# Moving the store of the mixer block's result from the SP queue to the ACT queue in the edge-score phase

A Trainium2 kernel in raw Bass, reviewed for correctness before it was run.

## The reference

~~~python
import numpy as np
import jax
import jax.numpy as jnp
def _softmax(x, axis=-1):
    return jax.nn.softmax(x, axis=axis)
def _gelu(x):
    return jax.nn.gelu(x, approximate=True)
def _silu(x):
    return jax.nn.silu(x)
def _sigmoid(x):
    return jax.nn.sigmoid(x)
def _layernorm(x, axis=-1, eps=1e-05):
    m = jnp.mean(x, axis=axis, keepdims=True)
    v = jnp.var(x, axis=axis, keepdims=True)
    return (x - m) / jnp.sqrt(v + eps)
def _scatter_add(tgt, idx, src, axis=0):
    return tgt.at[idx].add(src)
def _segment_sum(src, seg, n):
    return jax.ops.segment_sum(src, seg, n)
kernel_name = 'mk_gps_d1_gnn_r8_869160'
def setup_inputs(seed: int=0):
    np.random.seed(seed)
    _w = jnp.asarray
    def _rec_inputs():
        import jax
        import jax.numpy as jnp
        _gk = jax.random.key(seed)
        x = -8.776e-05 + 1 * jax.random.normal(jax.random.fold_in(_gk, 1), (6250, 256), jnp.float32)
        src = jax.random.randint(jax.random.fold_in(_gk, 2), (100000,), 0, 6250, jnp.int32)
        dst = jnp.minimum((6250 * jax.random.uniform(jax.random.fold_in(_gk, 3), (100000,)) ** 2.0).astype(jnp.int32), 49999)
        _o = jnp.argsort(dst, stable=True)
        src = src[_o]
        dst = dst[_o]
        edge_attr_64 = 0.000279952 + 1.00013 * jax.random.normal(jax.random.fold_in(_gk, 11), (100000, 64), jnp.float32)
        return (x, src, dst, edge_attr_64)
    x, src, dst, edge_attr_64 = _rec_inputs()
    def _L0_gnn_setup():
        import jax, jax.numpy as jnp
        import numpy as np
        N, E = (2500, 40000)
        IN_CH, EDGE_DIM = (256, 64)
        HEADS, OUT_CH = (8, 32)
        HC = HEADS * OUT_CH
        key = jax.random.key(seed)
        ks = jax.random.split(key, 12)
        s_in = 1.0 / np.sqrt(IN_CH)
        s_e = 1.0 / np.sqrt(EDGE_DIM)
        return {'x': jax.random.normal(ks[0], (N, IN_CH), dtype=jnp.float32), 'edge_index': jax.random.randint(ks[1], (2, E), 0, N, dtype=jnp.int64), 'edge_attr': jax.random.normal(ks[2], (E, EDGE_DIM), dtype=jnp.float32), 'Wq': jax.random.uniform(ks[3], (HC, IN_CH), jnp.float32, -s_in, s_in), 'bq': jnp.zeros((HC,), jnp.float32), 'Wk': jax.random.uniform(ks[4], (HC, IN_CH), jnp.float32, -s_in, s_in), 'bk': jnp.zeros((HC,), jnp.float32), 'Wv': jax.random.uniform(ks[5], (HC, IN_CH), jnp.float32, -s_in, s_in), 'bv': jnp.zeros((HC,), jnp.float32), 'We': jax.random.uniform(ks[6], (HC, EDGE_DIM), jnp.float32, -s_e, s_e), 'Wskip': jax.random.uniform(ks[7], (HC, IN_CH), jnp.float32, -s_in, s_in), 'bskip': jnp.zeros((HC,), jnp.float32)}
    _L0_gnn_all = _L0_gnn_setup()
    _L0_gnn_in = {k: v for k, v in _L0_gnn_all.items() if k in ('Wq', 'bq', 'Wk', 'bk', 'Wv', 'bv', 'We', 'Wskip', 'bskip')}
    del _L0_gnn_all
    def _L0_mix_setup():
        import jax, jax.numpy as jnp
        import numpy as np
        D_MODEL = 256
        NHEAD = 8
        D_HEAD = D_MODEL // NHEAD
        DIM_FF = 1024
        B, L = (4, 2048)
        LN_EPS = 1e-05
        def _layernorm(x, g, b):
            mu = jnp.mean(x, axis=-1, keepdims=True)
            var = jnp.mean((x - mu) ** 2, axis=-1, keepdims=True)
            return (x - mu) * jax.lax.rsqrt(var + LN_EPS) * g + b
        def _phi(x):
            return jnp.where(x > 0, x + 1.0, jnp.exp(x))
        key = jax.random.key(seed)
        ks = jax.random.split(key, 16)
        s_in = 1.0 / np.sqrt(D_MODEL)
        s_ff = 1.0 / np.sqrt(DIM_FF)
        inp = {'x': jax.random.normal(ks[0], (B, L, D_MODEL), dtype=jnp.float32), 'Wq': jax.random.normal(ks[1], (D_MODEL, D_MODEL), dtype=jnp.float32) * s_in, 'bq': jnp.zeros((D_MODEL,), jnp.float32), 'Wk': jax.random.normal(ks[2], (D_MODEL, D_MODEL), dtype=jnp.float32) * s_in, 'bk': jnp.zeros((D_MODEL,), jnp.float32), 'Wv': jax.random.normal(ks[3], (D_MODEL, D_MODEL), dtype=jnp.float32) * s_in, 'bv': jnp.zeros((D_MODEL,), jnp.float32), 'Wo': jax.random.normal(ks[4], (D_MODEL, D_MODEL), dtype=jnp.float32) * s_in, 'bo': jnp.zeros((D_MODEL,), jnp.float32), 'W1': jax.random.normal(ks[5], (D_MODEL, DIM_FF), dtype=jnp.float32) * s_in, 'b1': jnp.zeros((DIM_FF,), jnp.float32), 'W2': jax.random.normal(ks[6], (DIM_FF, D_MODEL), dtype=jnp.float32) * s_ff, 'b2': jnp.zeros((D_MODEL,), jnp.float32), 'ln1_g': jnp.ones((D_MODEL,), jnp.float32), 'ln1_b': jnp.zeros((D_MODEL,), jnp.float32), 'ln2_g': jnp.ones((D_MODEL,), jnp.float32), 'ln2_b': jnp.zeros((D_MODEL,), jnp.float32)}
        return inp
    _L0_mix_all = _L0_mix_setup()
    _L0_mix_in = {k: v for k, v in _L0_mix_all.items() if k in ('Wq', 'bq', 'Wk', 'bk', 'Wv', 'bv', 'Wo', 'bo', 'W1', 'b1', 'W2', 'b2', 'ln1_g', 'ln1_b', 'ln2_g', 'ln2_b')}
    del _L0_mix_all
    def _L0_ffn_setup():
        import jax, jax.numpy as jnp
        import numpy as np
        BN_EPS = 0.001
        def _bn(h, g, b, m, v):
            return g * (h - m) * jax.lax.rsqrt(v + BN_EPS) + b
        key = jax.random.key(seed)
        ks = jax.random.split(key, 8)
        B, F, Df = (256, 64, 256)
        E, H, D = (8, 256, 256)
        s1 = 1.0 / np.sqrt(Df)
        s2 = 1.0 / np.sqrt(H)
        return {'x': jax.random.normal(ks[0], (B, F, Df), jnp.float32), 'Wr': jax.random.normal(ks[1], (Df, E), jnp.float32) * s1, 'br': jnp.zeros((E,), jnp.float32), 'W1': jax.random.normal(ks[2], (E, Df, H), jnp.float32) * s1, 'b1': jnp.zeros((E, H), jnp.float32), 'g1': jnp.ones((E, H), jnp.float32), 'be1': jnp.zeros((E, H), jnp.float32), 'm1': jnp.zeros((E, H), jnp.float32), 'v1': jnp.ones((E, H), jnp.float32), 'W2': jax.random.normal(ks[3], (E, H, H), jnp.float32) * s2, 'b2': jnp.zeros((E, H), jnp.float32), 'g2': jnp.ones((E, H), jnp.float32), 'be2': jnp.zeros((E, H), jnp.float32), 'm2': jnp.zeros((E, H), jnp.float32), 'v2': jnp.ones((E, H), jnp.float32), 'Wo': jax.random.normal(ks[4], (E, H, D), jnp.float32) * s2, 'bo': jnp.zeros((E, D), jnp.float32)}
    _L0_ffn_all = _L0_ffn_setup()
    _L0_ffn_in = {k: v for k, v in _L0_ffn_all.items() if k in ('Wr', 'br', 'W1', 'b1', 'g1', 'be1', 'm1', 'v1', 'W2', 'b2', 'g2', 'be2', 'm2', 'v2', 'Wo', 'bo')}
    del _L0_ffn_all
    return {'x': x, 'src': src, 'dst': dst, 'edge_attr_64': edge_attr_64, 'L0_gnn_Wq': _L0_gnn_in['Wq'], 'L0_gnn_bq': _L0_gnn_in['bq'], 'L0_gnn_Wk': _L0_gnn_in['Wk'], 'L0_gnn_bk': _L0_gnn_in['bk'], 'L0_gnn_Wv': _L0_gnn_in['Wv'], 'L0_gnn_bv': _L0_gnn_in['bv'], 'L0_gnn_We': _L0_gnn_in['We'], 'L0_gnn_Wskip': _L0_gnn_in['Wskip'], 'L0_gnn_bskip': _L0_gnn_in['bskip'], 'L0_mix_Wq': _L0_mix_in['Wq'], 'L0_mix_bq': _L0_mix_in['bq'], 'L0_mix_Wk': _L0_mix_in['Wk'], 'L0_mix_bk': _L0_mix_in['bk'], 'L0_mix_Wv': _L0_mix_in['Wv'], 'L0_mix_bv': _L0_mix_in['bv'], 'L0_mix_Wo': _L0_mix_in['Wo'], 'L0_mix_bo': _L0_mix_in['bo'], 'L0_mix_W1': _L0_mix_in['W1'], 'L0_mix_b1': _L0_mix_in['b1'], 'L0_mix_W2': _L0_mix_in['W2'], 'L0_mix_b2': _L0_mix_in['b2'], 'L0_mix_ln1_g': _L0_mix_in['ln1_g'], 'L0_mix_ln1_b': _L0_mix_in['ln1_b'], 'L0_mix_ln2_g': _L0_mix_in['ln2_g'], 'L0_mix_ln2_b': _L0_mix_in['ln2_b'], 'L0_ffn_Wr': _L0_ffn_in['Wr'], 'L0_ffn_br': _L0_ffn_in['br'], 'L0_ffn_W1': _L0_ffn_in['W1'], 'L0_ffn_b1': _L0_ffn_in['b1'], 'L0_ffn_g1': _L0_ffn_in['g1'], 'L0_ffn_be1': _L0_ffn_in['be1'], 'L0_ffn_m1': _L0_ffn_in['m1'], 'L0_ffn_v1': _L0_ffn_in['v1'], 'L0_ffn_W2': _L0_ffn_in['W2'], 'L0_ffn_b2': _L0_ffn_in['b2'], 'L0_ffn_g2': _L0_ffn_in['g2'], 'L0_ffn_be2': _L0_ffn_in['be2'], 'L0_ffn_m2': _L0_ffn_in['m2'], 'L0_ffn_v2': _L0_ffn_in['v2'], 'L0_ffn_Wo': _L0_ffn_in['Wo'], 'L0_ffn_bo': _L0_ffn_in['bo']}
def reference(x, src, dst, edge_attr_64, L0_gnn_Wq, L0_gnn_bq, L0_gnn_Wk, L0_gnn_bk, L0_gnn_Wv, L0_gnn_bv, L0_gnn_We, L0_gnn_Wskip, L0_gnn_bskip, L0_mix_Wq, L0_mix_bq, L0_mix_Wk, L0_mix_bk, L0_mix_Wv, L0_mix_bv, L0_mix_Wo, L0_mix_bo, L0_mix_W1, L0_mix_b1, L0_mix_W2, L0_mix_b2, L0_mix_ln1_g, L0_mix_ln1_b, L0_mix_ln2_g, L0_mix_ln2_b, L0_ffn_Wr, L0_ffn_br, L0_ffn_W1, L0_ffn_b1, L0_ffn_g1, L0_ffn_be1, L0_ffn_m1, L0_ffn_v1, L0_ffn_W2, L0_ffn_b2, L0_ffn_g2, L0_ffn_be2, L0_ffn_m2, L0_ffn_v2, L0_ffn_Wo, L0_ffn_bo):
    import jax
    import jax.numpy as jnp
    def _L0_gnn_ref(x, edge_index, edge_attr, Wq, bq, Wk, bk, Wv, bv, We, Wskip, bskip):
        import jax, jax.numpy as jnp
        import numpy as np
        N, E = (2500, 40000)
        IN_CH, EDGE_DIM = (256, 64)
        HEADS, OUT_CH = (8, 32)
        HC = HEADS * OUT_CH
        n = x.shape[0]
        src, dst = (edge_index[0], edge_index[1])
        q = (x @ Wq.T + bq).reshape(n, HEADS, OUT_CH)
        k = (x @ Wk.T + bk).reshape(n, HEADS, OUT_CH)
        v = (x @ Wv.T + bv).reshape(n, HEADS, OUT_CH)
        e = (edge_attr @ We.T).reshape(-1, HEADS, OUT_CH)
        k_e = k[src] + e
        v_e = v[src] + e
        alpha = jnp.einsum('ehc,ehc->eh', q[dst], k_e) / jnp.sqrt(jnp.float32(OUT_CH))
        m = jax.ops.segment_max(alpha, dst, num_segments=n)
        m = jnp.where(jnp.isfinite(m), m, 0.0)
        p = jnp.exp(alpha - m[dst])
        s = jax.ops.segment_sum(p, dst, num_segments=n)
        w = p / (s[dst] + 1e-16)
        out = jax.ops.segment_sum(v_e * w[:, :, None], dst, num_segments=n)
        out = out.reshape(n, HC) + (x @ Wskip.T + bskip)
        return out
    def _L0_mix_ref(x, Wq, bq, Wk, bk, Wv, bv, Wo, bo, W1, b1, W2, b2, ln1_g, ln1_b, ln2_g, ln2_b):
        import jax, jax.numpy as jnp
        import numpy as np
        D_MODEL = 256
        NHEAD = 8
        D_HEAD = D_MODEL // NHEAD
        DIM_FF = 1024
        B, L = (4, 2048)
        LN_EPS = 1e-05
        def _layernorm(x, g, b):
            mu = jnp.mean(x, axis=-1, keepdims=True)
            var = jnp.mean((x - mu) ** 2, axis=-1, keepdims=True)
            return (x - mu) * jax.lax.rsqrt(var + LN_EPS) * g + b
        def _phi(x):
            return jnp.where(x > 0, x + 1.0, jnp.exp(x))
        Bq, Lq, _ = x.shape
        q = (x @ Wq + bq).reshape(Bq, Lq, NHEAD, D_HEAD)
        k = (x @ Wk + bk).reshape(Bq, Lq, NHEAD, D_HEAD)
        v = (x @ Wv + bv).reshape(Bq, Lq, NHEAD, D_HEAD)
        q_phi = _phi(q)
        k_phi = _phi(k)
        kv = jnp.einsum('blhd,blhe->bhde', k_phi, v)
        k_sum = k_phi.sum(axis=1)
        z = 1.0 / (jnp.einsum('blhd,bhd->blh', q_phi, k_sum) + 1e-06)
        out = jnp.einsum('blhd,bhde,blh->blhe', q_phi, kv, z)
        out = out.reshape(Bq, Lq, D_MODEL) @ Wo + bo
        x = _layernorm(x + out, ln1_g, ln1_b)
        ff = jax.nn.relu(x @ W1 + b1) @ W2 + b2
        x = _layernorm(x + ff, ln2_g, ln2_b)
        return x
    def _L0_ffn_ref(x, Wr, br, W1, b1, g1, be1, m1, v1, W2, b2, g2, be2, m2, v2, Wo, bo):
        import jax, jax.numpy as jnp
        import numpy as np
        BN_EPS = 0.001
        def _bn(h, g, b, m, v):
            return g * (h - m) * jax.lax.rsqrt(v + BN_EPS) + b
        feat = jnp.mean(x, axis=0)
        w = jax.nn.softmax(feat @ Wr + br, axis=-1)
        h = jnp.einsum('bfd,edh->bfeh', x, W1) + b1
        h = jax.nn.relu(_bn(h, g1, be1, m1, v1))
        h = jnp.einsum('bfeh,ehk->bfek', h, W2) + b2
        h = jax.nn.relu(_bn(h, g2, be2, m2, v2))
        y = jnp.einsum('bfeh,ehd->bfed', h, Wo) + bo
        return jnp.einsum('bfed,fe->bfd', y, w)
    edge_index = jnp.stack([src, dst])
    xn = _layernorm(x, axis=-1)
    x = x + _L0_gnn_ref(xn, edge_index, edge_attr_64, L0_gnn_Wq, L0_gnn_bq, L0_gnn_Wk, L0_gnn_bk, L0_gnn_Wv, L0_gnn_bv, L0_gnn_We, L0_gnn_Wskip, L0_gnn_bskip) + _L0_mix_ref(xn[None], L0_mix_Wq, L0_mix_bq, L0_mix_Wk, L0_mix_bk, L0_mix_Wv, L0_mix_bv, L0_mix_Wo, L0_mix_bo, L0_mix_W1, L0_mix_b1, L0_mix_W2, L0_mix_b2, L0_mix_ln1_g, L0_mix_ln1_b, L0_mix_ln2_g, L0_mix_ln2_b)[0]
    x = x + _L0_ffn_ref(_layernorm(x, axis=-1)[None], L0_ffn_Wr, L0_ffn_br, L0_ffn_W1, L0_ffn_b1, L0_ffn_g1, L0_ffn_be1, L0_ffn_m1, L0_ffn_v1, L0_ffn_W2, L0_ffn_b2, L0_ffn_g2, L0_ffn_be2, L0_ffn_m2, L0_ffn_v2, L0_ffn_Wo, L0_ffn_bo)[0]
    return x
_drawn_inputs = setup_inputs
def setup_inputs(seed=0):
    import zlib
    import numpy as np
    out = dict(_drawn_inputs(seed))
    spreads = {'L0_gnn_bq': (0.0, 0.753),
     'L0_gnn_bk': (0.0, 0.8),
     'L0_gnn_bv': (0.0, 0.1),
     'L0_gnn_bskip': (0.0, 0.1),
     'L0_mix_bq': (0.0, 0.8),
     'L0_mix_bk': (0.0, 0.8),
     'L0_mix_bv': (0.0, 0.1),
     'L0_mix_bo': (0.0, 0.1),
     'L0_mix_b1': (0.0, 0.275),
     'L0_mix_b2': (0.0, 0.1),
     'L0_mix_ln1_g': (1.0, 0.2),
     'L0_mix_ln1_b': (0.0, 0.1),
     'L0_mix_ln2_g': (1.0, 0.2),
     'L0_mix_ln2_b': (0.0, 0.1),
     'L0_ffn_br': (0.0, 0.459),
     'L0_ffn_b1': (0.0, 0.636),
     'L0_ffn_g1': (1.0, 0.6),
     'L0_ffn_be1': (0.0, 0.656),
     'L0_ffn_m1': (0.0, 0.638),
     'L0_ffn_v1': (1.0, 0.6),
     'L0_ffn_b2': (0.0, 0.457),
     'L0_ffn_g2': (1.0, 0.587),
     'L0_ffn_be2': (0.0, 0.484),
     'L0_ffn_m2': (0.0, 0.469),
     'L0_ffn_v2': (1.0, 0.6),
     'L0_ffn_bo': (0.0, 0.34)}
    factors = {'L0_mix_Wq': 8.0, 'L0_mix_Wk': 8.0, 'L0_mix_Wv': 8.0}
    for name, (base, spread) in spreads.items():
        noise = np.random.default_rng([zlib.crc32(name.encode()), seed]).standard_normal(out[name].shape)
        drawn = base * np.exp(spread * noise) if base else spread * noise
        out[name] = jnp.asarray(drawn.astype(out[name].dtype))
    for name, factor in factors.items():
        out[name] = (out[name] * factor).astype(out[name].dtype)
    return out
~~~

## The kernel before

This version passed the check below.

Parts that the change does not touch are left out, as marked.

~~~python
from contextlib import ExitStack
import numpy as np
import concourse.bass as bass
from concourse import mybir
F32 = mybir.dt.float32
I32 = mybir.dt.int32
F32R = mybir.dt.float32r
ALU = mybir.AluOpType
ACT = mybir.ActivationFunctionType
AX = mybir.AxisListType.X
N, E_, D, ED = 6250, 100000, 256, 64
H, C = 8, 32
T = 125
NT, ET = N // T, E_ // T
BN = 2 * T
NB = N // BN
FF = 1024
NX = 8
LN_EPS, BN_EPS, Z_EPS, S_EPS = 1e-5, 1e-3, 1e-6, 1e-16
EP, E2 = ET // 2, 2 * T
SB = 18
STEPS = NB * SB
SU = 6
SI = STEPS // SU
assert STEPS >= EP + NT - 1 and SB % SU == 0
RK, R, RA, RP = 9, 6, 3, 6
CH = 16
CE = E_ // CH
CT = ET // CH
RW = H + 2
PV = D + H
LAGD = 3
LAGW = LAGD + 3
LAGQ = 5
LAGP = 2
AHEAD_UP = 4
AHEAD_LOW = LAGQ + 3
LAG = 2
KV = 128 + H // 2
LAGS = 4
WALK = STEPS + LAGQ + SU
BIG = 1.0e30
SCALE = float(C) ** -0.5
R_GNN, R_MKV, R_BO, R_B2, R_G1, R_E1, R_G2, R_E2, R_BR = 0, 1024, 1536, 1792, 2048, 2304, 2560, 2816, 3072
ROWS = 3080
C_BQ, C_B1, C_G1, C_E1, C_FF = 0, 2, 10, 12, 14
COLS = C_FF + 10 * 16
# ... lines 48 to 61 left out
def build(nc, a, out):
    ctx = ExitStack()
    with ctx:
        def sb(name, shape, dt=F32):
            return ctx.enter_context(nc.sbuf_tensor(name, shape, dt))
        def sem(name):
            return ctx.enter_context(nc.semaphore(name))
        def dram(name, shape, dt=F32):
            return nc.dram_tensor(name, shape, dt).ap()
        k_tab, v_tab = dram("k_tab", (N, D)), dram("v_tab", (N, D))
        xn_d, xnt_d = dram("xn_d", (N, D)), dram("xnt_d", (2, 128, N))
        skip_d, res_d = dram("skip_d", (N, D)), dram("res_d", (N, D))
        walk_d, jb_d = dram("walk_d", (3, STEPS), I32), dram("jb_d", (SI, SU))
        fence_d = dram("fence_d", (4, 128))
        region_x = sb("region_x", [128, NT * PV])
        early = ExitStack()
        with early:
            weights = early.enter_context(nc.sbuf_tensor("weights", [128, 12288], F32))
            region_r = early.enter_context(nc.sbuf_tensor("region_r", [128, ET * (RW + 2) + ROWS], F32))
            region_s = early.enter_context(nc.sbuf_tensor("region_s", [128, 11400], F32))
# ... lines 82 to 163 left out
        my = carve(None, 2, 2, D, parts=T)
        mout = sb("mout", [T, 2, D])
        mx2 = sb("mx2", [T, 2, D])
        rec_tail = rec[:, :, :].rearrange("p e m -> p (e m)")[:, ET * H:ET * RW]
# ... lines 168 to 208 left out
        psum = ctx.enter_context(nc.psum_tensor("psum", [128, 8, 512], F32))
# ... lines 210 to 221 left out
        m_nd, m_an, m_att, m_at, m_o, m_x1 = sem("m_nd"), sem("m_an"), sem("m_att"), sem("m_at"), sem("m_o"), sem("m_x1")
        m_t, m_tc, m_h, m_hr, m_y, m_outr = sem("m_t"), sem("m_tc"), sem("m_h"), sem("m_hr"), sem("m_y"), sem("m_outr")
        m_stored, m_y_read, m_res_in = sem("m_stored"), sem("m_y_read"), sem("m_res_in")
        gather_go = sem("gather_go")
        gathered = [sem(f"gathered{r}") for r in range(RK)]
# ... lines 227 to 252 left out
        CONST_A, CONST_B = 16 * 6, 16 * 9
        block = ctx.enter_context(nc.Block())
        def node_rows(t_expr, k=1):
            return bass.ds(t_expr * T, k * T)
        def tile_pair(ref, place):
            return ref[:, bass.ds(place, 2, CH), :]
        def before(b, e, d):
            if e >= d:
# ... lines 261 to 265 left out
            for o in order:
                o.reset()
            with eng.Fori(1, n // 2) as it:
                body(it * 2, 0)
                body(it * 2 + 1, 1)
                for o in order:
                    o.reset()
            if n % 2:
                body(n - 1, 0)
                for o in order:
                    o.reset()
        @block.sync
        def _(sp):
            for i in range(5):
                sp.dma_start(x_all[:, i * 10:(i + 1) * 10, :],
                             a["x"][i * 10 * T:(i + 1) * 10 * T, :].rearrange("(t p) d -> p t d", p=T)).then_inc(x_in[i], 16)
            sp.dma_start(ident[:, :], a["ident"]).then_inc(c_a, 16)
            sp.dma_start(wcat, a["w_gnn"].rearrange("(c p) n -> p c n", p=128)).then_inc(c_a, 16)
            sp.dma_start(wmkv, a["w_mkv"].rearrange("(c p) n -> p c n", p=128)).then_inc(c_a, 16)
            sp.dma_start(rows[:, :], a["rows"]).then_inc(c_a, 16)
            sp.dma_start(cols[:, :], a["cols"]).then_inc(c_a, 16)
            sp.dma_start(blockm[:, :], a["blockm"]).then_inc(c_a, 16)
            sp.wait_ge(walk_ready, 1)
            sp.dma_start(walk_d.rearrange("w (i s) -> i w s", s=SU), walk_i[:, :, :]).then_inc(walk_out, 16)
            sp.dma_start(jb_d, walk_s[:, 3, :]).then_inc(walk_out, 16)
            sp.wait_ge(walk_clear, 1)
            sp.wait_ge(walk_out, 32)
            sp.dma_start(walk[0:1, 0, LAGW:LAGW + STEPS], walk_d[0:1, :]).then_inc(walk_in, 16)
            sp.dma_start(walk[0:1, 1, LAGQ:LAGQ + STEPS], walk_d[1:2, :]).then_inc(walk_in, 16)
            sp.dma_start(walk[0:1, 2, LAGP:LAGP + STEPS], walk_d[2:3, :]).then_inc(walk_in, 16)
            with nc.allow_non_contiguous_dma(reason="one row to every partition"):
                sp.dma_start(jb_all, jb_d.rearrange("i s -> (i s)").partition_broadcast(T)).then_inc(walk_in, 16)
            def store_a(t, u):
                sp.wait_ge(xnt_ready, t + 1)
                sp.wait_ge(xnb_ready, t + 1)
                sp.dma_start(xn_d[node_rows(t), :], xnb[:, u, :]).then_inc(a_stored[u], 16)
                sp.dma_start(xnt_d[:, :, node_rows(t)].rearrange("c p n -> p c n"), xnt[:, u]).then_inc(a_stored[u], 16)
                sp.wait_ge(gnn_out, t + 1)
                for i, tab in enumerate((k_tab, v_tab)):
                    sp.dma_start(tab[node_rows(t), :], kv[:, u, i * D:(i + 1) * D]).then_inc(a_stored[u], 16)
                sp.dma_start(skip_d[node_rows(t), :], skp[:, u, :]).then_inc(a_stored[u], 16)
            twice(sp, NT, store_a)
            sp.wait_ge(mkv_done, NT)
            sp.dma_start(wmq, a["w_mq"].rearrange("(c p) n -> p c n", p=128)).then_inc(c_b, 16)
            sp.dma_start(wmo, a["w_mo"].rearrange("(c p) n -> p c n", p=128)).then_inc(c_b, 16)
            sp.dma_start(wm1, a["w_m1"].rearrange("(c p) n -> p c n", p=128)).then_inc(c_b, 16)
            sp.dma_start(wm2, a["w_m2"].rearrange("(c p) n -> p c n", p=128)).then_inc(c_b, 16)
            for half in range(2):
                sp.dma_start(we[half * ED:(half + 1) * ED, :], a["w_e"]).then_inc(c_b, 16)
            sp.dma_start(iota[:, :], a["iota"]).then_inc(c_b, 16)
            sp.dma_start(wr[:, :, :], a["w_r"].rearrange("(c p) n -> p c n", p=128)).then_inc(c_b, 16)
            sp.dma_start(bo_e[:, :], a["bo_e"]).then_inc(c_b, 16)
            for u in range(2):
                sp.wait_ge(a_stored[u], 16 * 5 * (NT // 2))
            sp.wait_ge(state_ready, 1)
            def load_mix(b, u):
                wait(sp, m_x1, b - 1)
                sp.dma_start(mxt[:, u], xnt_d[:, :, bass.ds(b * BN, BN)].rearrange("c p n -> p c n")).then_inc(m_in[u], 16)
                sp.dma_start(mxn[:, u], xn_d[bass.ds(b * BN, BN), :].rearrange("(t p) d -> p t d", p=T)).then_inc(m_in[u], 16)
            def load_skip(b):
                wait(sp, m_outr, b)
                sp.dma_start(mres[:, :, :], skip_d[bass.ds(b * BN, BN), :].rearrange("(t p) d -> p t d", p=T)).then_inc(m_res_in, 16)
            dst_all = a["dst"]
            sp.wait_ge(walk_in, 64)
            regs = [sp.alloc_register(f"sp_pair{s}") for s in range(SU)]
            late = [sp.alloc_register(f"sp_late{s}") for s in range(SU)]
            def load_dst(k, ra, reg):
                i = sp.snap(reg, min_val=0, max_val=EP - 1)
                wait(sp, hott_ready, k - RA + 1)
                sp.dma_start(dstb[:, ra, :], dst_all[bass.ds(i * E2, E2)].partition_broadcast(T)).then_inc(dstb_in[ra], 16)
            def b_body(b, u):
                load_mix(b, u)
                for s in range(SB):
                    k, ra = b * SB + s, s % RA
                    if s % SU == 0:
                        sp.load(regs, walk[0:1, 0, bass.ds(k + LAGW, SU)])
                        sp.load(late, walk[0:1, 0, bass.ds(k, SU)])
                    i = sp.snap(regs[s % SU], min_val=0, max_val=EP - 1)
                    wait(sp, att_low, k - RA + 1)
                    for half in range(2):
                        sp.dma_start(att_b[half * ED:(half + 1) * ED, ra, :], a["attr_t"][:, bass.ds(i * E2, E2)]).then_inc(att_in[ra], 16)
                    if s >= LAGW or not (isinstance(b, int) and b == 0):
                        load_dst(k - LAGW, (s - LAGW) % RA, late[s % SU])
                    if s == 0 and not (isinstance(b, int) and b < 2):
                        load_skip(b - 2)
                    if s == SB - 1 and not (isinstance(b, int) and b < 2):
                        store_mix(b - 2)
            def store_mix(b):
                sp.wait_ge(m_outr, b + 1)
                sp.dma_start(res_d[bass.ds(b * BN, BN), :].rearrange("(t p) d -> p t d", p=T), mout[:, :, :]).then_inc(m_stored, 16)
            with nc.allow_non_contiguous_dma(reason="one row to every partition"):
                twice(sp, NB, b_body)
                sp.load(late, walk[0:1, 0, STEPS:STEPS + SU])
                for s in range(LAGW):
                    load_dst(STEPS - LAGW + s, (STEPS - LAGW + s) % RA, late[s])
            for b in (NB - 2, NB - 1):
                load_skip(b)
                store_mix(b)
            sp.wait_ge(score_done, STEPS)
            for i, name in enumerate(("w_x1", "w_x2", "w_xo")):
                sp.dma_start(wx[i].rearrange("p e c n -> p (e c) n"),
                             a[name].rearrange("(k p) n -> p k n", p=128)).then_inc(c_ff, 16)
            sp.wait_ge(m_stored, 16 * NB)
            dst_flat = a["dst"].rearrange("(c n) -> c n", c=CH)
            with nc.allow_non_contiguous_dma(reason="replicates dst over the heads"):
                for c in range(CH):
                    sp.dma_start(sc_di[c * H:(c + 1) * H, :],
                                 dst_flat[c:c + 1, :].broadcast_to((H, CE))).then_inc(dst_in, 16)
                sp.wait_ge(ends_ready, 1)
                sp.dma_start(fence_d.rearrange("k p -> p k"), ends[:, 0:4]).then_inc(fence_out, 16)
                sp.wait_ge(fence_out, 16)
                sp.dma_start(fence[:, 0:4, :], fence_d.rearrange("k (c h) -> h k c", h=H)).then_inc(fence_in, 16)
                sp.wait_ge(carry_ready, 1)
                sp.dma_start(fence_d[0:2, :].rearrange("k (c h) -> h k c", h=H), fence[:, 8:10, :]).then_inc(fence_out, 16)
                sp.wait_ge(fence_out, 32)
                sp.dma_start(ends[:, 4:6], fence_d[0:2, :].rearrange("k p -> p k")).then_inc(fence_in, 16)
            sp.wait_ge(back_out, CT)
            def d_body(it):
                sp.load(regs, walk[0:1, 0, bass.ds(it * SU + LAGW, SU)])
                for s in range(SU):
                    k, ra = it * SU + s, s % RA
                    i = sp.snap(regs[s], min_val=0, max_val=EP - 1)
                    wait(sp, ev_done, k - RA + 1)
                    sp.dma_start(att_d[0:ED, ra, :], a["attr_t"][:, bass.ds(i * E2, E2)]).then_inc(attv_in[ra], 16)
            d_body(0)
            with sp.Fori(1, SI) as it:
                d_body(it)
            sp.wait_ge(acc_done, STEPS)
            def load_res(b, u):
                if not (isinstance(b, int) and b < 2):
                    sp.wait_ge(f_xn, b - 1)
                sp.dma_start(fres[:, u], res_d[bass.ds(b * BN, BN), :].rearrange("(t p) d -> p t d", p=T)).then_inc(f_in[u], 16)
            def store_out(b, u):
                sp.wait_ge(f_outr, b + 1)
                sp.dma_start(out[bass.ds(b * BN, BN), :].rearrange("(t p) d -> p t d", p=T), fyb[:, u]).then_inc(f_stored[u], 16)
            load_res(0, 0)
            load_res(1, 1)
            def e_body(b, u):
                load_res(b + 2, u)
                store_out(b, u)
            e_body(0, 0)
            e_body(1, 1)
            with sp.Fori(1, (NB - 2) // 2) as it:
                e_body(it * 2, 0)
                e_body(it * 2 + 1, 1)
            e_body(NB - 3, 0)
            store_out(NB - 2, 1)
            store_out(NB - 1, 0)
            sp.wait_ge(f_stored[0], 16 * ((NB + 1) // 2))
            sp.wait_ge(f_stored[1], 16 * (NB // 2))
        @block.gpsimd
        def _(pool):
            pool.dma_start(wz[:, :], a["dst_last"].broadcast_to((SI, EP))).then_inc(last_in, 16)
            nc.gpsimd.iota(wi[:, :], [[T, EP]], base=0, channel_multiplier=0).then_inc(walk_steps, 1)
            nc.gpsimd.iota(walk_k[:, 0:SU], [[T, SU]], base=0, channel_multiplier=T * SU).then_inc(walk_steps, 1)
            nc.gpsimd.iota(walk_k[:, SU:2 * SU], [[1, SU]], base=0, channel_multiplier=SU).then_inc(walk_steps, 1)
            nc.gpsimd.iota(node_i[:, :], [[0, 1]], base=0, channel_multiplier=1).then_inc(walk_steps, 1)
            pool.dma_start(src_t[:, :], a["src_t"]).then_inc(c_walk, 16)
            pool.dma_start(dst_t[:, :], a["dst_t"]).then_inc(c_walk, 16)
            pool.wait_ge(skip_row_ready, 1)
            def a_body(t, u):
                pool.wait_ge(xn_ready, t + 1)
                if not (isinstance(t, int) and t < 2):
                    pool.wait_ge(a_stored[u], (t - u) * 40)
                nc.gpsimd.tensor_tensor(xnb[:, u, :], xn[:, u, :], rows[:, R_BO:R_BO + D], ALU.add)
                x_t = x_all[:, bass.ds(t, 1), :].rearrange("p o d -> p (o d)")
                nc.gpsimd.tensor_tensor(x_t, x_t, skip_row, ALU.add).then_inc(xnb_ready, 1)
            twice(pool, NT, a_body)
            for u in range(2):
                pool.wait_ge(a_stored[u], 16 * 5 * (NT // 2))
            def b_body(b):
                for s in range(SB):
                    k, r = b * SB + s, s % RK
                    pool.wait_ge(e_copied, k + 1)
                    pool.sem_inc(gather_go, 1)
                    for w in range(2):
                        nc.gpsimd.indirect_dma_start(
                            kg[r][:, w, :], None, k_tab, bass.IndirectOffsetOnAxis(idx[:, r, w:w + 1], 0), compute_op=ALU.add
                        ).then_inc(gathered[r], 16)
            b_body(0)
            with pool.Fori(1, NB) as b:
                b_body(b)
            def d_body(it):
# ... lines 449 to 460 left out
        def _(pe):
# ... lines 462 to 533 left out
            def qprod(k, s, reg):
# ... lines 535 to 537 left out
                for w in range(2):
                    last = mm(psum[0:T, 2 + s % 2, w * D:(w + 1) * D], hott[:, s % RA, w * T:(w + 1) * T],
                              q_all[:, bass.ds(j, 1), :].rearrange("p o d -> p (o d)"), start=True, stop=True)
                last.then_inc(q_done, 1)
            def mix(b, u, g):
# ... lines 543 to 611 left out
            def b_body(b, u):
                for s in range(SB):
                    k = b * SB + s
                    if s % SU == 0:
                        pe.load(regs, walk[0:1, 1, bass.ds(k, SU)])
                    eproj_parts(k, s)
                    if s >= LAGQ or not (isinstance(b, int) and b == 0):
                        qprod(k - LAGQ, (s - LAGQ) % SB, regs[s % SU])
                    if s in late_at and not (isinstance(b, int) and b == 0):
                        mix(b - 1, 1 - u, late_at[s])
# ... lines 622 to 625 left out
            for s in range(LAGQ):
                qprod(STEPS - LAGQ + s, SB - LAGQ + s, regs[s])
            for g in late_at.values():
                mix(NB - 1, 0, g)
# ... lines 630 to 733 left out
                    if e == 7 and not last_block:
                        router(b + 1, 1 - u)
            prelude(0, 0)
            router(0, 0)
            e_body(0, 0)
            e_body(1, 1)
            with pe.Fori(1, NB // 2) as it:
                e_body(it * 2, 0)
                e_body(it * 2 + 1, 1)
            e_body(NB - 1, 0, last_block=True)
            layer2(NB - 1, NX - 1)
            layer3(NB - 1, NX - 2)
            layer3(NB - 1, NX - 1)
        @block.scalar
        def _(act):
            copy, fn = nc.scalar.copy, nc.scalar.activation
            order = Order(act, act_o)
            def a_body(t, u):
                act.wait_ge(xn_turned, t + 1)
                wait(act, mkv_done, t - 1)
                if not (isinstance(t, int) and t < 2):
                    act.wait_ge(a_stored[u], (t - u) * 40)
                copy(xnt[:, u].rearrange("p c n -> p (c n)"), psum[:, u, 0:2 * T])
                copy(xnt_h[:, u].rearrange("p c n -> p (c n)"), psum[:, u, 0:2 * T]).then_inc(xnt_ready, 1)
                if not (isinstance(t, int) and t == 0):
                    phi_k(t - 1, 1 - u)
            def phi_k(t, u):
                act.wait_ge(kt_ready, t + 1)
                wait(act, kphi_ready, t - 1)
                fn(krelu[:, u, :], kt[:, u, :], ACT.Relu)
                fn(kexp[:, u, :], kt[:, u, :], ACT.Exp).then_inc(kexp_ready, 1)
            act.wait_ge(c_a, CONST_A)
            for half in range(2):
                cut = slice(half * 512, (half + 1) * 512)
                copy(wcat_p[0][:, :, cut], wcat[:, :, cut]).then_inc(wa_up, 1)
            copy(wmkv_p[0], wmkv).then_inc(wa_up, 1)
            twice(act, NT, a_body)
            phi_k(NT - 1, 1)
            act.wait_ge(state_ready, 1)
            act.wait_ge(c_a, CONST_A)
            act.wait_ge(c_walk, 32)
            act.wait_ge(walk_in, 64)
            act.wait_ge(jneg_ready, 1)
            act.wait_ge(c_b, CONST_B)
            copy(we_h[:, :], we[:, :]).then_inc(we_parts, 1)
            regs = [act.alloc_register(f"act_pair{s}") for s in range(SU)]
            def upper_att(k, s, turn_of):
                act.wait_ge(att_in[s % RA], turn_of * 32)
                wait(act, e_done, k - RP + 1)
                copy(att_parts[:, s % RP, :], att_b[:, s % RA, :]).then_inc(att_up, 1)
            def start_edges(k, s, reg):
                i = act.snap(reg, min_val=0, max_val=EP - 1)
                wait(act, red_done, k - RK + 1)
                copy(idx[:, s % RK, :], src_t[:, bass.ds(i * 2, 2)])
                act.wait_ge(e_done, k + 1)
                copy(kg[s % RK], psum[0:T, s % 2, :].rearrange("p (w d) -> p w d", w=2)).then_inc(e_copied, 1)
            def one_hot(k, s, turn_of):
                act.wait_ge(dstb_in[s % RA], turn_of * 16)
                wait(act, q_done, k - RA + 1)
                order(fn(hott[:, s % RA, :], dstb[:, s % RA, :], ACT.Abs, bias=jneg[:, bass.ds(k, 1)]))
                fn(hott[:, s % RA, :], hott[:, s % RA, :], ACT.Relu, bias=1.0, scale=-1.0).then_inc(hott_ready, 1)
            def mix(b, g):
                if g == "phi":
                    act.wait_ge(m_q, b + 1)
                    for c in range(2):
                        fn(mq[:, c, :], psum[:, 7, c * BN:(c + 1) * BN], ACT.Relu, bias=cols[:, C_BQ + c:C_BQ + c + 1])
                        last = fn(mqe[:, c, :], psum[:, 7, c * BN:(c + 1) * BN], ACT.Exp, bias=cols[:, C_BQ + c:C_BQ + c + 1])
                    last.then_inc(m_exp, 1)
                elif g == "turn":
                    act.wait_ge(m_att, b + 1)
                    copy(mat[:, :, :].rearrange("p c n -> p (c n)"), psum[:, 4, 0:2 * BN]).then_inc(m_at, 1)
                elif g == "turn1":
                    act.wait_ge(m_t, b + 1)
                    for c in range(2):
                        last = fn(mx1t[:, c, :], psum[:, 4, c * BN:(c + 1) * BN], ACT.Identity,
                                  scale=cols[:, C_G1 + c:C_G1 + c + 1], bias=cols[:, C_E1 + c:C_E1 + c + 1])
                    last.then_inc(m_tc, 1)
                else:
                    pair = g
                    act.wait_ge(m_h, b * 4 + pair + 1)
                    for o in range(2):
                        n = 2 * pair + o
                        last = fn(mh[:, n, :], psum[:, 5 + pair % 2, o * BN:(o + 1) * BN], ACT.Relu,
                                  bias=cols[:, C_B1 + n:C_B1 + n + 1])
                    last.then_inc(m_hr, 1)
            mix_at, late_at = {2: "phi", 10: "turn"}, {1: "turn1", 4: 0, 6: 1, 9: 2, 11: 3}
            def b_body(b, u):
                for s in range(SB):
                    k = b * SB + s
                    if s % SU == 0:
                        act.load(regs, walk[0:1, 0, bass.ds(k + LAGW, SU)])
                    start_edges(k, s, regs[s % SU])
                    if not (isinstance(b, int) and b == NB - 1 and s + AHEAD_UP >= SB):
                        upper_att(k + AHEAD_UP, s + AHEAD_UP, b * (SB // RA) + (s + AHEAD_UP) // RA + 1)
                    if s >= LAGD or not (isinstance(b, int) and b == 0):
                        one_hot(k - LAGD, (s - LAGD) % SB, b * (SB // RA) + s // RA)
                    if s in mix_at:
                        mix(b, mix_at[s])
                    if s in late_at and not (isinstance(b, int) and b == 0):
                        mix(b - 1, late_at[s])
            for s in range(AHEAD_UP):
                upper_att(s, s, s // RA + 1)
            twice(act, NB, b_body, (order,))
            for s in range(LAGD):
                one_hot(STEPS - LAGD + s, SB - LAGD + s, STEPS // RA)
            for g in late_at.values():
                mix(NB - 1, g)
            order.reset()
            act.wait_ge(score_done, STEPS)
            for bt in range(CT):
                act.wait_ge(turned, bt + 1)
                copy(sc_a[:, bt * T:(bt + 1) * T], psum[:, bt % 4, 0:T]).then_inc(turned_out, 1)
            act.wait_ge(shifted, 1)
            fn(sc_a, sc_a, ACT.Exp, scale=SCALE).then_inc(exped, 1)
            sview = rec[:, :, :].rearrange("p (b c) m -> p b c m", c=CH)
            for bt in range(CT):
                act.wait_ge(back, bt + 1)
                copy(sview[:, bt, :, 0:H], psum[0:T, bt % 4, 0:128].rearrange("p (c h) -> p c h", c=CH)).then_inc(back_out, 1)
            act.wait_ge(back_out, CT)
            act.wait_ge(rec_ready, 2)
            def d_body(it):
                act.load(regs, walk[0:1, 2, bass.ds(it * SU + LAGP, SU)])
                for s in range(SU):
                    k = it * SU + s
                    place = act.snap(regs[s], min_val=0, max_val=ET - CH - 1)
                    wait(act, sum_done, k - R + 1)
                    copy(pv[:, s, :, D:D + RW], tile_pair(rec, place))
                    act.wait_ge(ev_done, k + 1)
                    copy(vg[:, s, :, :], psum[0:T, s % 2 * 2:s % 2 * 2 + 2, 0:D]).then_inc(meta_ready, 1)
            d_body(0)
            with act.Fori(1, SI) as it:
                d_body(it)
            act.wait_ge(acc_done, STEPS)
            def turned_x(b, u):
                act.wait_ge(f_t, b + 1)
                if not (isinstance(b, int) and b < 2):
                    act.wait_ge(f_lg, b)
                    act.wait_ge(f_h1, (b - 1) * NX)
                copy(fxh[:, u].rearrange("p c n -> p (c n)"), psum[:, 6, 0:2 * BN]).then_inc(f_xh, 1)
            def upper_weights(e):
                for i in range(3):
                    copy(wxh[i][:, e].rearrange("p c n -> p (c n)"), wx[i][:, e].rearrange("p c n -> p (c n)")).then_inc(f_wh, 1)
            def relu(done, used, low, ready, bk, to, layer, b, e):
                n = b * NX + e
                act.wait_ge(done, n + 1)
                wait(act, low, n)
                for o in range(2):
                    col = e * 2 + o
                    last = fn(fh[:, layer, o, :], psum[:, bk + e % 2, o * BN:(o + 1) * BN], ACT.Relu,
                              bias=bns[:, layer, 1, col:col + 1], scale=bns[:, layer, 0, col:col + 1])
                order(last)
                wait(act, used, n - 1)
                copy(to[:, e % 2].rearrange("p c n -> p (c n)"), fh[:, layer].rearrange("p c n -> p (c n)")).then_inc(ready, 1)
            def e_body(b, u, last_block=False):
                for e in range(NX):
                    if isinstance(b, int) and b == 0 and e < NX - 2:
                        upper_weights(e + 2)
                    relu(f_h1, f_h2, f_r1, f_r1h, 0, fh1h, 0, b, e)
                    if e == 0:
                        act.wait_ge(f_sm, b + 1)
                        fn(fsm[:, u, 0:16], fsm[:, u, 0:16], ACT.Exp).then_inc(f_ex, 1)
                    if before(b, e, 1):
                        relu(f_h2, f_y, f_r2, f_r2h, 2, fh2h, 1, *before(b, e, 1))
                    if e == 1:
                        act.wait_ge(f_wt, b + 1)
                        copy(fwt[:, u, :], psum[0:NX, 7, 256:256 + BN]).then_inc(f_wtc, 1)
                    if e == 6 and not last_block:
                        turned_x(b + 1, 1 - u)
            act.wait_ge(c_ff, 48)
            copy(wr_h[:, :, :], wr[:, :, :]).then_inc(f_wh, 1)
            upper_weights(0)
            upper_weights(1)
            act.wait_ge(bn_ready, 2)
            turned_x(0, 0)
            e_body(0, 0)
            e_body(1, 1)
            order.reset()
            with act.Fori(1, NB // 2) as it:
                e_body(it * 2, 0)
                e_body(it * 2 + 1, 1)
                order.reset()
            e_body(NB - 1, 0, last_block=True)
            relu(f_h2, f_y, f_r2, f_r2h, 2, fh2h, 1, NB - 1, NX - 1)
        @block.vector
        def _(dve):
            tt, ts, stt = nc.vector.tensor_tensor, nc.vector.tensor_scalar, nc.vector.scalar_tensor_tensor
            order = Order(dve, dve_o)
            def signal(ins, sem, value):
                ins.then_inc(sem, 1)
                dve.wait_ge(sem, value)
            def root_start(x, eps, y):
                order(ts(x, x, eps, None, ALU.add))
                order(ts(y.bitcast(I32), x.bitcast(I32), 1, None, ALU.logical_shift_right))
# ... lines 927 to 977 left out
            def ln(t, u):
                wait(dve, xn_turned, t - 1)
                wait(dve, xnb_ready, t - 1)
                one, st = bass.ds(t, 1), xstat[:, bass.ds(t, 1), :].rearrange("p o k -> p (o k)")
                ts(xn[:, u, :], x_all[:, one, :].rearrange("p o d -> p (o d)"), st[:, 0:1], st[:, 2:3],
                   ALU.subtract, ALU.mult).then_inc(xn_ready, 1)
# ... lines 984 to 990 left out
            def tables(t, u, last_tile):
                dve.wait_ge(sq_done, t + 1)
                dve.wait_ge(xnb_ready, t + 1)
                if not (isinstance(t, int) and t < 2):
                    dve.wait_ge(a_stored[u], (t - u) * 40)
                x_t = x_all[:, bass.ds(t, 1), :].rearrange("p o d -> p (o d)")
                order(tt(skp[:, u, :], psum[0:T, 2, 0:D], x_t, ALU.add))
                tt(x_t, psum[0:T, 2, D:2 * D], rows[:, R_GNN + D:R_GNN + 2 * D], ALU.add).then_inc(sq_read, 1)
# ... lines 999 to 1078 left out
            def mix(b, u, g):
# ... lines 1080 to 1111 left out
                elif g == "sum2":
                    dve.wait_ge(m_y, b + 1)
                    wait(dve, m_stored, b * 16)
                    signal(tt(mout[:, :, :], psum[0:T, 6, :].rearrange("p (t d) -> p t d", t=2), my[:, u], ALU.add), m_y_read, b + 1)
                    order(tt(mout[:, :, :], mout[:, :, :], row2(R_B2), ALU.add))
                elif g == "stats2":
                    norm_stats(mout)
                elif g == "norm2":
                    order(norm_apply(mout, mx2))
                elif g == "gain2":
                    order(tt(mx2[:, :, :], mx2[:, :, :], row2(R_G2), ALU.mult))
                elif g == "add2":
                    dve.wait_ge(m_res_in, (b + 1) * 16)
                    tt(mout[:, :, :], mx2[:, :, :], mres[:, :, :], ALU.add).then_inc(m_outr, 1)
            mix_at = {0: "phi", 3: "attend", 8: "sum1", 9: "stats1", 10: "root", 11: "root2", 12: "norm1", 13: "gain1"}
            late_at = {15: "sum2", 16: "stats2", 17: "root"}
            last_at = {1: "root2", 4: "norm2", 5: "gain2", 6: "add2"}
            def b_body(b, u):
                for s in range(SB):
                    k = b * SB + s
                    if s % SU == 0:
                        dve.load(regs, walk[0:1, 2, bass.ds(k, SU)])
                    if not (isinstance(b, int) and b == NB - 1 and s + AHEAD_LOW >= SB):
                        lower_att(k + AHEAD_LOW, s + AHEAD_LOW)
                    if s in last_at and not (isinstance(b, int) and b < 2):
# ... lines 1137 to 1139 left out
                    if s in mix_at:
                        mix(b, u, mix_at[s])
                    multiply(k, s, b * (SB // RK) + s // RK + 1)
                    if s >= 1 or not (isinstance(b, int) and b == 0):
                        total(k - 1, (s - 1) % SB)
                    if s >= LAGP or not (isinstance(b, int) and b == 0):
                        keep(k - LAGP, (s - LAGP) % SB, regs[s % SU])
            for s in range(AHEAD_LOW):
                lower_att(s, s)
            twice(dve, NB, b_body, (order,))
            total(STEPS - 1, SB - 1)
            dve.load(regs, walk[0:1, 2, STEPS:STEPS + SU])
            for s in range(LAGP):
                keep(STEPS - LAGP + s, SB - LAGP + s, regs[s])
            for g in last_at.values():
                mix(NB - 2, (NB - 2) % 2, g)
# ... lines 1156 to 1208 left out
            def add(k, s, reg):
                j = dve.snap(reg, min_val=0, max_val=NT - 1)
                dve.wait_ge(sum_done, k + 1)
                wait(dve, acc_done, k)
                to = acc[:, bass.ds(j, 1), :].rearrange("p o f -> p (o f)")
                tt(to, to, psum[0:T, 4 + s % 2, 0:PV], ALU.add).then_inc(acc_done, 1)
            def d_body(it):
                dve.load(regs, walk[0:1, 1, bass.ds(it * SU + LAGQ - LAG, SU)])
                for s in range(SU):
                    k = it * SU + s
                    dve.wait_ge(meta_ready, k + 1)
                    wait(dve, sum_done, k - RA + 1)
                    for w in range(2):
                        ts(hot[:, s % RA, w, :], iota[:, :], jb_all[:, bass.ds(k, 1)], pv[:, s, w, D + H:D + H + 1], ALU.add, ALU.is_equal)
                    dve.wait_ge(v_in[s], it * 32 + 32)
                    tt(pv[:, s, :, 0:D].rearrange("p w (h c) -> p w h c", h=H), vg[:, s].rearrange("p w (h c) -> p w h c", h=H),
# ... lines 1225 to 1234 left out
            def residual(b, u):
                dve.wait_ge(f_in[u], (b // 2 + 1) * 16 if isinstance(b, int) else (b - u) * 8 + 16)
                wait(dve, f_t, b)
                both = acc[:, bass.ds(b * 2, 2), :]
                rs = fsm[:, u, 16:32].rearrange("p (t h) -> p t h", t=2)
                order(ts(rs, both[:, :, D:PV], S_EPS, None, ALU.add))
                order(nc.vector.reciprocal(rs, rs))
                for t in range(2):
                    one = acc[:, bass.ds(b * 2 + t, 1), :].rearrange("p o f -> p (o f)")
                    i = tt(fgn[:, t, :].rearrange("p (h c) -> p h c", h=H), one[:, 0:D].rearrange("p (h c) -> p h c", h=H),
                           rs[:, t, :].unsqueeze(2).broadcast_to((T, H, C)), ALU.mult)
# ... lines 1246 to 1343 left out
_OUT = (N, D)
def kernel(**inputs):
# ... lines 1346 to 1385 left out
    aps = {n: nc.dram_tensor("in_" + n, v.shape, _mybir.dt.from_np(v.dtype), kind="ExternalInput").ap()
           for n, v in arrays.items()}
    out = nc.dram_tensor("out_0", _OUT, F32, kind="ExternalOutput").ap()
# ... lines 1389 to 1392 left out
~~~

## The change

The finished mixer block `mout` is written to `res_d` by the Activation queue instead of the SP queue, so that SP is left with the loads of attributes, destinations and mixer inputs. The store goes at step 14 of the block two later, when `m_outr` for that block should already have arrived, so ACT should hardly wait. The last two blocks are stored after ACT's own mixer tail. `m_stored` keeps its meaning for VectorE and SP.

~~~diff
--- before.py
+++ after.py
@@ -347,21 +347,15 @@
                     if s >= LAGW or not (isinstance(b, int) and b == 0):
                         load_dst(k - LAGW, (s - LAGW) % RA, late[s % SU])
                     if s == 0 and not (isinstance(b, int) and b < 2):
                         load_skip(b - 2)
-                    if s == SB - 1 and not (isinstance(b, int) and b < 2):
-                        store_mix(b - 2)
-            def store_mix(b):
-                sp.wait_ge(m_outr, b + 1)
-                sp.dma_start(res_d[bass.ds(b * BN, BN), :].rearrange("(t p) d -> p t d", p=T), mout[:, :, :]).then_inc(m_stored, 16)
             with nc.allow_non_contiguous_dma(reason="one row to every partition"):
                 twice(sp, NB, b_body)
                 sp.load(late, walk[0:1, 0, STEPS:STEPS + SU])
                 for s in range(LAGW):
                     load_dst(STEPS - LAGW + s, (STEPS - LAGW + s) % RA, late[s])
             for b in (NB - 2, NB - 1):
                 load_skip(b)
-                store_mix(b)
             sp.wait_ge(score_done, STEPS)
             for i, name in enumerate(("w_x1", "w_x2", "w_xo")):
                 sp.dma_start(wx[i].rearrange("p e c n -> p (e c) n"),
                              a[name].rearrange("(k p) n -> p k n", p=128)).then_inc(c_ff, 16)
@@ -815,8 +809,11 @@
                         n = 2 * pair + o
                         last = fn(mh[:, n, :], psum[:, 5 + pair % 2, o * BN:(o + 1) * BN], ACT.Relu,
                                   bias=cols[:, C_B1 + n:C_B1 + n + 1])
                     last.then_inc(m_hr, 1)
+            def store_mix(b):
+                act.wait_ge(m_outr, b + 1)
+                act.dma_start(res_d[bass.ds(b * BN, BN), :].rearrange("(t p) d -> p t d", p=T), mout[:, :, :]).then_inc(m_stored, 16)
             mix_at, late_at = {2: "phi", 10: "turn"}, {1: "turn1", 4: 0, 6: 1, 9: 2, 11: 3}
             def b_body(b, u):
                 for s in range(SB):
                     k = b * SB + s
@@ -830,15 +827,19 @@
                     if s in mix_at:
                         mix(b, mix_at[s])
                     if s in late_at and not (isinstance(b, int) and b == 0):
                         mix(b - 1, late_at[s])
+                    if s == 14 and not (isinstance(b, int) and b < 2):
+                        store_mix(b - 2)
             for s in range(AHEAD_UP):
                 upper_att(s, s, s // RA + 1)
             twice(act, NB, b_body, (order,))
             for s in range(LAGD):
                 one_hot(STEPS - LAGD + s, SB - LAGD + s, STEPS // RA)
             for g in late_at.values():
                 mix(NB - 1, g)
+            for b in (NB - 2, NB - 1):
+                store_mix(b)
             order.reset()
             act.wait_ge(score_done, STEPS)
             for bt in range(CT):
                 act.wait_ge(turned, bt + 1)
~~~

## The check

The check is the build for the chip, then a run in the instruction-level simulator with its race detector on. The run must end, and the outputs must be finite and agree with the reference within bounds. The ways it can end:

A. it passes
B. a data race: two accesses to the same memory (SBUF, PSUM or DRAM) that nothing orders, a PSUM bank conflict among them
C. a semaphore race: a wait that different increments can meet, or an increment or clear that is not ordered with a wait and can change what the wait sees
D. deadlock or hang: instructions wait on each other for ever, whether the build finds the cycle, the simulator stops, or the run times out
E. NaN or inf turns up in an output or on the way
F. wrong values: finite, but they differ from the reference by more than the check allows
G. a read of memory that was never written or still holds another tile's data, or an access out of bounds
H. the build refuses the kernel: no space, an operand or instruction that the hardware rules do not allow, or a check of the builder such as low-precision accumulation
I. the chip stops the program with an error

## The review, before the run

**The moved wait and `mout`.** DVE writes `mout` in "sum2" through "add2", and "add2" increments `m_outr`. ACT then runs `act.wait_ge(m_outr, b + 1)` and issues the DMA. The next "sum2" holds on `wait(dve, m_stored, b * 16)`. Each block adds 16, so the 25 blocks give the 400 that SP expects in `sp.wait_ge(m_stored, 16 * NB)`. Only one store is in flight at a time, because block b's "sum2" needs all earlier stores complete. No semaphore race is seen.

**Deadlock in the steady state.** In trip b, DVE runs "add2" of b-2 at s=6 and "sum2" of b-1 at s=15. ACT stores b-2 at s=14. To reach s=14, ACT needs `red_done` of 6 steps into the block, `e_done` for step 14, and relus of block b-1 whose PSUM bank was released by "sum2" of b-2 one trip earlier. To reach s=6, DVE needs `att_up` for step 14, which ACT gives at s=10. No cycle.

**Deadlock in the tail.** ACT runs `mix(NB - 1, g)`, then stores 23 and 24. DVE's "sum2" of 24 waits for store 23, and nothing in ACT's preceding relus needs that "sum2". SP's `load_skip(24)` needs `m_outr` 24, from "add2" of block 23. This closes.

**Trips and addresses.** `twice` gives b = 0, 1, then 2..23, then 24. The guard skips b < 2, so blocks 0..22 are stored in the loop and 23, 24 after it. The access patterns are those SP used, with a contiguous last dimension. ACT may issue an HWDGE copy, as the Trainium skill's DMA page says. `res_d` is read back only after SP's `m_stored` wait.

**What SP no longer waits for.** This deserves the least trust. The old SP tail was `load_skip(24)`, `store_mix(24)`, `score_done`, then the three `wx` loads. `store_mix(24)` held SP on `m_outr >= 25`. That value follows "add2" of block 24, hence "sum2" and `m_y` 25, hence every PE matmul of the last mixer block.

The new SP tail holds only on `m_outr >= 24` (from `load_skip(24)`) and on `score_done >= STEPS`. Neither evidently covers the feed-forward of block 24. PE runs it after its last `qprod`, in `for g in late_at.values(): mix(NB - 1, 0, g)`. DVE's last `keep` calls and "add2" of block 23 do not need it. The `m_stored` wait, which would restore the order, stands after the `wx` loads.

**Does `wx` share memory with that work?** The carving is not shown, but the sizes speak. `weights` is `[128, 12288]`. `wx` is three tensors of 8 x 2 x 256 = 4096 words per partition, exactly 12288. The mixer weights `wmq`, `wmo`, `wm1`, `wm2` take 512 + 512 + 2048 + 2048 = 5120 words. They are loaded only after `sp.wait_ge(mkv_done, NT)`, which is how an overlay on the first phase's `wcat` and `wmkv` would be guarded. So `wx` very likely overwrites `wm1` and `wm2`, with that guard gone.

The window is real. After the last `keep`, DVE has a few 512-column operations before `m_outr` reaches 24, while PE still has four relu-coupled hidden pairs and the second layer to run. The `wx` DMA write and the PE reads have no order, and a race detector should report that before any output is compared.

**Other SP accesses.** `mxt`/`mxn` are guarded by `m_x1`, `dstb` by `hott_ready`, `att_b` by `att_low`, and `mres` by `m_outr >= b`. None relied on the removed wait. The `sc_di` loads stay behind `m_stored`.

**Numerics, shapes, build.** No arithmetic, dtype or shape changes. ACT gains one dynamic DMA address, a small demand on registers.

Chances: A 0.16, B 0.74, C 0.02, D 0.03, E 0.01, F 0.02, G 0.01, H 0.01, I 0.00.

Forecast: B

## The result

The version failed with a data race.

~~~text
RaceCondition: Single-core race (core 0)
WRITE(weights) without proper synchronization with prior op READ(weights) which is PE instruction #5073, but this WRITE is only synchronized with PE instructions through #5068. The current op is SDMA packets on HWDGE queue of SP (qSPDynamicHW) engines 0,1,2,3,4,5,6,7,8,9,10,11,12,13,14,15 (#1702 on engine 0).
Prior Instruction I-4913 :  PE Matmult wait:S[m_tc]>=25 out=[dt.float32@psum_set+2560:[[4096, 128], [1, 250]]] in=[dt.float32@region_s_set+4024:[[11400, 128], [1, 250]], dt.float32@weights_set+4096:[[12288, 128], [1, 128]]] start_tensor_calc=True stop_tensor_calc=False tile_size=(128, 128) tile_position=(0, 0) 
Current Instruction I-1914 :  SP DMACopy out=[dt.float32@weights_set+4096:[[12288, 128], [256, 16], [1, 256]]] in=[dt.float32@in_w_x2_set:[[256, 128], [32768, 16], [1, 256]]] queue=qSPDynamicHW mode=Copy oob_is_err=True cce_op=AluOpType.bypass single_packet=False ant_dge_precooked=True  update:S[const_ff]+=16
~~~

## The repair

A later version passed the same check. Against the failing version:

~~~diff
--- before.py
+++ after.py
@@ -350,22 +350,22 @@
                         load_skip(b - 2)
             with nc.allow_non_contiguous_dma(reason="one row to every partition"):
                 twice(sp, NB, b_body)
                 sp.load(late, walk[0:1, 0, STEPS:STEPS + SU])
                 for s in range(LAGW):
                     load_dst(STEPS - LAGW + s, (STEPS - LAGW + s) % RA, late[s])
             for b in (NB - 2, NB - 1):
                 load_skip(b)
             sp.wait_ge(score_done, STEPS)
+            sp.wait_ge(m_stored, 16 * NB)
             for i, name in enumerate(("w_x1", "w_x2", "w_xo")):
                 sp.dma_start(wx[i].rearrange("p e c n -> p (e c) n"),
                              a[name].rearrange("(k p) n -> p k n", p=128)).then_inc(c_ff, 16)
-            sp.wait_ge(m_stored, 16 * NB)
             dst_flat = a["dst"].rearrange("(c n) -> c n", c=CH)
             with nc.allow_non_contiguous_dma(reason="replicates dst over the heads"):
                 for c in range(CH):
                     sp.dma_start(sc_di[c * H:(c + 1) * H, :],
                                  dst_flat[c:c + 1, :].broadcast_to((H, CE))).then_inc(dst_in, 16)
                 sp.wait_ge(ends_ready, 1)
                 sp.dma_start(fence_d.rearrange("k p -> p k"), ends[:, 0:4]).then_inc(fence_out, 16)
                 sp.wait_ge(fence_out, 16)
                 sp.dma_start(fence[:, 0:4, :], fence_d.rearrange("k (c h) -> h k c", h=H)).then_inc(fence_in, 16)
~~~

## Which parts matter

Each of these was run through the same check:

- only the part of the repair at lines 359 to 359 (from `for i, name in enumerate(("w_x1", "w_x2", "w_xo")):`) of the failing version: passed the check
- only the part of the repair at lines 362 to 362 (from `sp.wait_ge(m_stored, 16 * NB)`) of the failing version: failed with a data race, as before

## Why

**The fault.** The change deletes `store_mix(b)` from SP's tail loop `for b in (NB - 2, NB - 1):`. That call did two jobs. It stored the block, and through `sp.wait_ge(m_outr, b + 1)` it held SP until VectorE had finished mixer block b. NB = 6250 / 250 = 25, so the last call waited for `m_outr` 25. The next SP work is the `wx` loads, so this wait also kept the new weights off the old ones.

After the change SP passes `load_skip(24)`, which needs only `m_outr` 24, and then `sp.wait_ge(score_done, STEPS)`. The loop `for i, name in enumerate(("w_x1", "w_x2", "w_xo")):` starts right behind. The wait `sp.wait_ge(m_stored, 16 * NB)` now implies the end of block 24, but it stands after the loop.

**How the message comes about.** The write is the `w_x2` load: 16 chunks of 256 words from `weights_set+4096`, so words 4096 to 8191 of each partition. The read is a PE matmul of 128 columns from `weights_set+4096`.

ACT increments `m_tc` once per block, in "turn1", so a matmul waiting for `m_tc` 25 belongs to block 24. Its output at `psum_set+2560` is bank 2560 / 512 = 5. That fits the hidden layer, whose results ACT reads from `psum[:, 5 + pair % 2, ...]`. So the first layer of the last mixer block's feed-forward reads its weights while SP may already be replacing them. The checker finds SP ordered behind PE only through #5068, and the read is #5073.

`m_outr` 24 cannot cover it, because "add2" of block 23 needs nothing from the feed-forward of block 24. `score_done` evidently does not cover it either, by the message.

**The repair.** It puts `sp.wait_ge(m_stored, 16 * NB)` before the `wx` loop and removes the same wait after it. The runs of the parts decide. The insertion alone passes; the removal alone fails with the same race. The removed line is only redundant once the earlier one exists.

The inserted wait is a real cure. 16 * 25 = 400 requires store 24 to complete. ACT issues that store after `act.wait_ge(m_outr, b + 1)` with b = 24, so after "add2" of block 24. That follows "sum2", which waits for `m_y` 25. The PE line that raises `m_y` is left out above, but "sum2" reads the second layer's result from `psum[0:T, 6, :]`, and PE matmuls complete in order, so the first-layer reads are finished too. The count cannot be met early, since "sum2" of block 24 itself waits for `m_stored` 384.

It closes no cycle: ACT's store of block 24 stands before `act.wait_ge(score_done, STEPS)` and before its `c_ff` wait.

A direct `sp.wait_ge(m_outr, NB)` before the loop would give the `wx` loads back the wait they had stood behind (not run).

The guard `s == 14`, ACT as the issuing engine and the handling of `mout` needed no change. The passing repair keeps all of them.

**Not settled.** The report names one conflict. Whether the `w_x1` and `w_xo` loads also overlap weights still in use is not shown, because the carving of `weights` is left out.

## On a chip

Yes, it would do harm there if the DMA landed first: PE would multiply block 24's activations by expert weights, giving wrong mixer values for the last 250 rows with no error to mark it. The Trainium skill's architecture page says the engines run in parallel and are ordered only by semaphores, and the code has none between these two accesses. How often the DMA would win on a chip is not shown.

## The review in hindsight

The review was right. The deciding step was to ask what the deleted call had held back besides its own DMA: "`store_mix(24)` held SP on `m_outr >= 25`". It compared this with the new tail, "only on `m_outr >= 24`" and `score_done`. It then inferred the shared memory from the sizes, 3 x 4096 = 12288 words against the shape of `weights`.

One detail was left open. The review counted 5120 words of mixer weights, which is right, but did not place them. Packed from word 0 in the order it lists, word 4096 would lie in `wm2`. The tool shows a first-layer read at word 4096, so the real layout is another one. The conclusion did not depend on it, because `wx` fills the whole of `weights`.

## What to carry to other kernels

When a DMA moves to another engine's queue, its wait moves with it, and everything later in the old queue may lose the ordering that the wait gave. List the buffers that the following instructions on the old queue overwrite or read, and look for each for another wait that covers its earlier readers and writers. Look hardest at the tail after a loop, where one wait often stands in for the end of a whole phase. A wait that implies the right event protects nothing issued ahead of it.
